# A change to a kernel

A Trainium2 kernel in raw Bass. Each change is traced through the code before it is run; then its result is given, and at the end why.

## The inputs

From the reference program:

~~~python
kernel_name = 'mk_adj_preln_d1_adj_256_972561'
_drawn_inputs = setup_inputs
def setup_inputs(seed: int = 0):
    np.random.seed(seed)
    _w = jnp.asarray
    def _rec_inputs():
        import jax
        import jax.numpy as jnp
        _gk = jax.random.key(seed)
        x = -0.0005207 + 1.001 * jax.random.normal(jax.random.fold_in(_gk, 1), (8192, 256), jnp.float32)
        _a = jax.random.bernoulli(jax.random.fold_in(_gk, 2), 0.000976562, (8192, 8192))
        adj = _a.astype(jnp.int32)
        return x, adj
    x, adj = _rec_inputs()
    def _L0_gnn_setup():
        import jax, jax.numpy as jnp
        import numpy as np
        MIN_NORM = 1e-15
        EPS = 1e-07
        MASK_FILL = -9000000000000000.0
        def logmap0(x, c):
            K = 1.0 / c
            sqrtK = K ** 0.5
            y = x[:, 1:]
            y_norm = jnp.clip(jnp.linalg.norm(y, axis=-1, keepdims=True), MIN_NORM)
            theta = jnp.clip(x[:, :1] / sqrtK, 1.0 + EPS)
            res = sqrtK * jnp.arccosh(theta) * y / y_norm
            return jnp.concatenate([jnp.zeros_like(x[:, :1]), res], axis=1)
        def proj(x, c):
            K = 1.0 / c
            y = x[:, 1:]
            x0 = jnp.sqrt(K + jnp.sum(y * y, axis=-1, keepdims=True))
            return jnp.concatenate([x0, y], axis=1)
        def expmap0(u, c):
            K = 1.0 / c
            sqrtK = K ** 0.5
            x = u[:, 1:]
            x_norm = jnp.clip(jnp.linalg.norm(x, axis=-1, keepdims=True), MIN_NORM)
            theta = x_norm / sqrtK
            res = jnp.concatenate([sqrtK * jnp.cosh(theta), sqrtK * jnp.sinh(theta) * x / x_norm], axis=1)
            return proj(res, c)
        key = jax.random.key(seed)
        k1, k2, k3, k4, k5 = jax.random.split(key, 5)
        N, D_in, D_out = (8192, 256, 256)
        x = jax.random.normal(k1, (N, D_in), dtype=jnp.float32)
        adj = jax.random.randint(k2, (N, N), 0, 2, dtype=jnp.int32)
        W_gcn = jax.random.normal(k3, (D_in - 1, D_out - 1), dtype=jnp.float32)
        std_w = 1.414 * (2.0 / (D_out + D_out)) ** 0.5
        W_att = jax.random.normal(k4, (D_out, D_out), dtype=jnp.float32) * std_w
        std_a = 1.414 * (2.0 / (2 * D_out + 1)) ** 0.5
        a_att = jax.random.normal(k5, (2 * D_out, 1), dtype=jnp.float32) * std_a
        return {'x': x, 'adj': adj, 'k': 1, 'W_gcn': W_gcn, 'W_att': W_att, 'a_att': a_att}
    _L0_gnn_all = _L0_gnn_setup()
    _L0_gnn_in = {k: v for k, v in _L0_gnn_all.items() if k in ('W_gcn', 'W_att', 'a_att', )}
    del _L0_gnn_all
    return {
        "x": x,
        "adj": adj,
        "L0_gnn_W_gcn": _L0_gnn_in["W_gcn"],
        "L0_gnn_W_att": _L0_gnn_in["W_att"],
        "L0_gnn_a_att": _L0_gnn_in["a_att"],
    }
def setup_inputs(seed=0):
    import zlib
    import numpy as np
    out = dict(_drawn_inputs(seed))
    spreads = {}
    factors = {}
    for name, (base, spread) in spreads.items():
        noise = np.random.default_rng([zlib.crc32(name.encode()), seed]).standard_normal(out[name].shape)
        drawn = base * np.exp(spread * noise) if base else spread * noise
        out[name] = jnp.asarray(drawn.astype(out[name].dtype))
    for name, factor in factors.items():
        out[name] = (out[name] * factor).astype(out[name].dtype)
    return out
~~~

## The kernel

This version passes the check below. Parts that the changes do not touch are left out, as marked.

~~~python
import math
from contextlib import ExitStack
import concourse.bass as bass
from concourse import mybir
ALU = mybir.AluOpType
ACT = mybir.ActivationFunctionType
AX = mybir.AxisListType
F32 = mybir.dt.float32
BF16 = mybir.dt.bfloat16
F16 = mybir.dt.float16
U32 = mybir.dt.uint32
I32 = mybir.dt.int32
P = 128
QUAD = 4
B32 = P // QUAD
LN_EPS = 1e-5
NORM_FLOOR2 = 1e-30
NORM_FLOOR = 1e-15
THETA_MIN = 1.0 + 2.0 ** -23
ACOSH_MIN = math.acosh(THETA_MIN)
# ... lines 21 to 33 stand in the diff
class Chain:
    def __init__(self, eng, sem, base):
        self.eng, self.sem, self.base, self.n = eng, sem, base, 0
    def __call__(self, ins):
        ins.then_inc(self.sem, 1)
        self.n += 1
        self.settle()
    def go(self, ins):
        ins.then_inc(self.sem, 1)
        self.n += 1
    def settle(self, but=0):
        self.eng.wait_ge(self.sem, self.base + self.n - but)
def gnn_kernel(nc, x, adj, w_gcn, w_att, a_att, out):
    N, D = x.shape
    DH = D // P
    NQ = N // QUAD
    TILES = N // P
    PAIRS = TILES // 2
    CHUNKS = 8
    CT = TILES // CHUNKS
    CP = CT // 2
    IB = 512
    BLOCKS = N // IB
    G32 = IB // B32
    QTR = 4
    QN = NQ // QTR
    UNITS = 2 * QTR
    UT = TILES // UNITS
    UM = UT // 2
    SLOTS = 2 * UT
    RT = IB // P
    HB = 4
    with ExitStack() as ctx:
# ... lines 67 to 75 left out
        NRAW = 2
        raw = [sb(f"raw{i}", [P, G32 * QN], BF16)[:, :] for i in range(NRAW)]
# ... lines 78 to 82 left out
        xt = [row_buffer(i).rearrange("p (k d) -> p k d", d=D) for i in (3, 4)]
# ... lines 84 to 91 left out
        wa = prep[:, D:3 * D].rearrange("p (h d) -> p h d", h=DH)
        wgT = prep[:, 3 * D:5 * D].rearrange("p (h d) -> p h d", h=DH)
        mT = [sb(f"mT{i}", [P, UM, G32, B32], U32) for i in range(2)]
        ms = sb("ms", [P, SLOTS, IB], BF16)
        wg = sb("wg", [P, DH, 2 * D - 1], F32)
# ... lines 97 to 101 left out
        hmean = sb("hmean", [P, D], F32)
# ... lines 103 to 113 left out
        e8 = sb("e8", [P, 16, 8], F32)
# ... lines 115 to 122 left out
        psum = pb("psum", [P, 2 * RT, 2 * D])
        acc = [[psum[:, b * RT + k, :] for k in range(RT)] for b in range(2)]
        pm, pm2 = acc[1][2], acc[1][3]
        hTp = acc[0][0:2]
        zp = [psum[:, 2:4, :], psum[:, 4:6, :]]
        Z0, F0, Z1 = D - 1 - ZB, D - 1, 2 * D - 1
        wide_turn, wide_top = acc[1][0:2]
        consts_set = sem("consts_set")
# ... lines 131 to 135 left out
        prep_multiplied = sem("prep_multiplied")
        folded = sem("folded")
        joined = sem("joined")
# ... lines 139 to 170 left out
        v_fin = sem("v_fin")
# ... lines 172 to 182 left out
        split = sem("split")
# ... lines 184 to 203 left out
        adj_loaded = [sem(f"adj_loaded{i}") for i in range(QTR)]
        is_set = sem("is_set")
# ... lines 206 to 218 left out
        norm_ready = sem("norm_ready")
        cosh_ready = sem("cosh_ready")
        rows_ready = sem("rows_ready")
        xt_loaded = [sem(f"xt_loaded{i}") for i in range(2)]
        stored = [sem(f"stored{i}") for i in range(2)]
        x_nodes = x.rearrange("(a m w e) d -> a w m (e d)", a=QUAD, w=B32, e=2)
        x_rows = x.rearrange("(b k p) d -> b p k d", k=RT, p=P)
# ... lines 226 to 232 stand in the diff
            return n + 1 if n < 2 else 3 + (n - 2) // 2 if n < 2 * CP else 4 + n // CP
        def high_by_act(t):
            return t < UT or (t >= 2 * UT and t % UM != UM - 1)
# ... lines 236 to 239 left out
        def _(sp):
            def load_x(c):
                for a in range(QUAD):
# ... lines 243 to 254 stand in the diff
                dst = xz_t[a * B32:(a + 1) * B32, CT // 2:CT, :]
                sp.dma_start(dst.rearrange("p (m e) d -> p m (e d)", e=2),
                             x_nodes[a, :, CP // 2:CP, :]).then_inc(x_loaded[0], 16)
            for c in range(1, CHUNKS):
                load_x(c)
            def load_rows(j, b):
                sp.dma_start(xt[b][:, :, :], x_rows[j, :, :, :]).then_inc(xt_loaded[b], 16)
            def store_rows(j, b):
                sp.wait_ge(rows_ready, j + 1)
                sp.dma_start(out_rows[j, :, :, :], xt[b][:, :, :]).then_inc(stored[b], 16)
            sp.wait_ge(flag_ready, 1)
            is_wide = sp.value_load(wide_flag[0:1, 0:1])
            with sp.If(is_wide == 0):
                sp.wait_ge(split, TILES)
                load_rows(0, 0)
                load_rows(1, 1)
                with sp.Fori(0, BLOCKS // 2 - 1) as k:
                    for b in range(2):
# ... lines 273 to 282 stand in the diff
                    for a in range(QUAD):
                        dst = h32[a * B32:(a + 1) * B32, bass.ts(c, CT), :]
                        sp.dma_start(dst.rearrange("p (m e) d -> p m (e d)", e=2),
                                     x_nodes[a, :, bass.ts(c, CP), :]).then_inc(x_again, 16)
                sp.wait_ge(wide_free, 1)
                load_rows(0, 0)
                with sp.Fori(0, BLOCKS - 1) as j:
                    store_rows(j, 0)
                    sp.wait_ge(stored[0], 16 * (j + 1))
                    load_rows(j + 1, 0)
                store_rows(BLOCKS - 1, 0)
                sp.wait_ge(stored[0], 16 * BLOCKS)
        @block.gpsimd
        def _(pool):
            pool.memset(ident[:, :], 0.0).then_inc(ident_cleared, 1)
            pool.wait_ge(ident_cleared, 1)
            pool.affine_select(out=ident[:, :], in_=ident[:, :], compare_op=ALU.not_equal, fill=1.0, base=0,
                               pattern=[[-1, P]], channel_multiplier=1).then_inc(consts_set, 1)
            pool.memset(ones[:, :], 1.0).then_inc(consts_set, 1)
            def load_adj(ib, q, buf=None):
                buf = q if buf is None else buf
                for a in range(QUAD):
                    dst = raw[buf][a * B32:(a + 1) * B32, :].rearrange("p (g n) -> p g n", g=G32)
                    pool.dma_start(dst, adj_v[ib, a, :, :, q * QN:(q + 1) * QN]).then_inc(adj_loaded[buf], 16)
            pool.wait_ge(x_loaded[CHUNKS // 2], 16 * QUAD)
            for q in range(NRAW):
                load_adj(0, q)
            pool.wait_ge(transposed, 2)
            load_adj(0, 2, buf=0)
# ... lines 312 to 329 stand in the diff
                        pool.wait_ge(wide_free, ib + 1)
                        load_adj(ib, q)
        @block.scalar
        def _(act):
# ... lines 334 to 348 left out
            def hT_copy(n):
                act.wait_ge(h_transposed, n + 1)
                after(act, z_multiplied, n - 1)
# ... lines 352 to 358 stand in the diff
                    h_square(n + 1)
                if n == 21:
                    act.wait_ge(kappa2_ready, 1)
# ... lines 362 to 378 left out
                if n == 30:
                    act.wait_ge(h_squared, PAIRS)
                    act.wait_ge(h_squared_a, PAIRS)
                    act.activation(ny2[:, B], ny2[:, B], ACT.Sqrt).then_inc(y_root, 1)
# ... lines 383 to 390 left out
            def scale_unit(ib, u):
                n = ib * UNITS + u
                act.wait_ge(transposed, n + 1)
                first = isinstance(ib, int) and ib == 0
                if first:
                    act.wait_ge(beta_ready, 1 if u * UT < A.stop else 2)
# ... lines 397 to 400 left out
                for j in range(UT):
# ... lines 402 to 409 left out
                    if not (first and u < 2):
                        act.wait_ge(multiplied, (n - 2) * UT + (j + 1))
                    act.activation(ms[:, (u % 2) * UT + j, :], src, ACT.Copy,
                                   scale=factor[:, u * UT + j:u * UT + j + 1]).then_inc(scaled, 1)
            def exp_rows(j, b):
                for k in range(RT):
                    act.wait_ge(neg_ready, j * RT + (k + 1))
                    act.activation(erow[b][:, k, :], erow[b][:, k, :], ACT.Exp).then_inc(exp_ready, 1)
            def exp_square_rows(j, b):
                for k in range(RT):
                    act.wait_ge(neg_ready, j * RT + (k + 1))
                    act.activation(erow[b][:, k, :], erow[b][:, k, :], ACT.Exp).then_inc(exp_ready, 1)
                    act.wait_ge(elu_ready, j * RT + (k + 1))
                    act.wait_ge(elu_squared, j * RT + k)
                    act.activation(junk_a[:, 0:D - 1], hrow[:, k, 1:D], ACT.Square,
                                   accum_out=e8[:, 0, k:k + 1]).then_inc(elu_squared, 1)
            def square_rows(j, b, serial=False):
                for k in range(RT):
# ... lines 428 to 430 left out
                    act.activation(junk_a[:, 0:D - 1], hrow[:, k, 1:D], ACT.Square,
                                   accum_out=e8[:, 0, k:k + 1]).then_inc(elu_squared, 1)
            def ln_rows(j, b):
                act.wait_ge(ln_arg, j + 1)
                act.activation(e8[:, 5, 0:RT], e8[:, 5, 0:RT], ACT.Ln).then_inc(ln_ready, 1)
            def tanh_rows(j, b):
                act.wait_ge(scale_ready, j + 1)
                for k in range(RT):
                    act.activation(erow[b][:, k, :], hrow[:, k, :], ACT.Tanh,
                                   scale=e8[:, 6, k:k + 1]).then_inc(tanh_ready, 1)
            def cosh_rows(j, b):
                act.wait_ge(norm_ready, j + 1)
                act.activation(e8[:, 10, 0:RT], e8[:, 8, 0:RT], ACT.Exp).then_inc(cosh_ready, 1)
            rows = {2: exp_rows, 3: square_rows, 4: ln_rows, 5: tanh_rows, 6: cosh_rows}
            def main(ib, b, prev, done=0):
                for u in range(done, UNITS):
# ... lines 447 to 449 left out
            for a in range(QUAD):
                dst = xz_t[a * B32:(a + 1) * B32, 0:CT // 2, :]
                act.dma_start(dst.rearrange("p (m e) d -> p m (e d)", e=2),
                              x_nodes[a, :, 0:CP // 2, :]).then_inc(x_first, 16)
            h_tiles(0)
            act.wait_ge(prep_multiplied, 1)
# ... lines 456 to 461 stand in the diff
            weight_exp(B, 2)
            act.wait_ge(flag_ready, 1)
            is_wide = act.value_load(wide_flag[0:1, 0:1])
            with act.If(is_wide == 0):
                main(0, 0, False, done=1)
                main(1, 1, True)
                with act.Fori(0, BLOCKS // 2 - 1) as k:
                    for b in range(2):
                        main(2 * k + 2 + b, b, True)
                exp_square_rows(BLOCKS - 1, 1)
                for f in (ln_rows, tanh_rows, cosh_rows):
                    f(BLOCKS - 1, 1)
            with act.Else():
                act.wait_ge(x_again, 16 * QUAD * CHUNKS)
                for t in range(TILES):
# ... lines 477 to 486 left out
                act.wait_ge(again_squared, TILES)
                act.activation(n_, n2, ACT.Sqrt).then_inc(again_root, 1)
                with act.Fori(0, BLOCKS) as j:
                    for t in range(TILES):
                        act.wait_ge(logit_ready, j * TILES + (t + 1))
# ... lines 492 to 498 left out
        def _(pe):
            pe.wait_ge(consts_set, 5)
            def keep_warm(bank, count):
                for _ in range(count):
                    pe.transpose(bank[:, 0:P], ones[:, :], ident[:, :])
            def turn_weights():
                pe.wait_ge(weights_loaded, 16 * 3)
                for m in range(DH):
                    for h in range(DH):
                        i = pe.transpose(pm[:, m * D + h * P:m * D + (h + 1) * P], wg[:, h, m * P:(m + 1) * P],
                                         ident[:, :])
                i.then_inc(prep_multiplied, 1)
            def join_weights():
                pe.wait_ge(prep_ready, 1)
                pe.wait_ge(folded, 1)
                for h in range(DH):
                    for m in range(DH):
                        i = pe.matmul(pm2[:, h * D:(h + 1) * D], wgT[:, m, h * P:(h + 1) * P], wa[:, m, :],
                                      start=(m == 0), stop=(m == DH - 1))
                i.then_inc(prep_multiplied, 1)
            def column_norms():
                pe.wait_ge(w_squared, 2)
                for h in range(DH):
                    i = pe.matmul(pm[:, 0:D], ones[:, :], w_squares[:, h, :], start=(h == 0), stop=(h == DH - 1))
                i.then_inc(w_summed, 1)
            def turn(n):
                pe.wait_ge(h_ready, 2 * n + 2)
                after(pe, hT_copied, n - 1)
                for h in range(DH):
# ... lines 528 to 531 left out
            def mult(n):
# ... lines 533 to 535 left out
                for e in range(2):
                    for h in range(DH):
                        i = pe.matmul(zp[n % 2][:, e, Z0:Z1], hT[n % 2][:, h, e, :], wg[:, h, Z0:Z1],
                                      start=(h == 0), stop=(h == DH - 1))
                i.then_inc(z_multiplied, 1)
            def cross(part):
                pe.wait_ge(extremes_ready, part)
                after(pe, extremes_copied, part - 1)
                pe.transpose(pm2[0:4, 0:P], sc[:, 0:4], ident[:, :]).then_inc(extremes_turned, 1)
            def spread(part):
                pe.wait_ge(extremes_set, 2 * part)
                pe.matmul(pm2[:, P:P + 2], ones[0:4, :], sc[0:4, 5:7], start=True, stop=True).then_inc(extremes_spread, 1)
            keep_warm(acc[0][1], 26)
            turn_weights()
# ... lines 550 to 556 stand in the diff
                if n == 29:
                    spread(1)
                mult(n)
# ... lines 560 to 563 left out
            def node_sums(u):
                if u == 0:
                    pe.wait_ge(cf_ready, 1)
                pe.wait_ge(split, (u + 1) * UT)
                for t in range(u * UT, (u + 1) * UT):
                    for h in range(DH):
                        for part in range(2):
                            i = pe.matmul((pm, pm2)[h][:, 0:3], g[:, t, part, h * P:(h + 1) * P], cf[:, t, :],
                                          start=(t == 0 and part == 0), stop=(t == TILES - 1 and part == 1))
# ... lines 573 to 578 left out
            def multiply(ib, b, u, first):
                for j in range(UT):
                    t = u * UT + j
                    if first:
# ... lines 583 to 589 left out
                        pe.wait_ge(split, t + 1)
                        if u == UNITS - 1 and j == UM:
                            node_sums(u)
                        if u == UNITS - 1 and j == UT - 1:
                            spread_mean()
                    pe.wait_ge(scaled, ib * TILES + (t + 1))
                    for k in range(RT):
                        i = pe.matmul(acc[b][k][:, :], ms[:, t % SLOTS, k * P:(k + 1) * P],
# ... lines 598 to 612 stand in the diff
                                      start=(t == 0), stop=(t == TILES - 1))
# ... lines 614 to 621 stand in the diff
                    if u == 0 and not (isinstance(ib, int) and ib < 2):
                        pe.wait_ge(acc_read, (ib - 1) * RT)
                    multiply(ib, b, u, isinstance(ib, int) and ib == 0)
# ... lines 625 to 627 left out
            with pe.If(is_wide == 0):
                main(0, 0, done=1)
                main(1, 1)
                with pe.Fori(0, BLOCKS // 2 - 2) as k:
                    for b in range(2):
                        main(2 * k + 2 + b, b)
                main(BLOCKS - 2, 0)
                main(BLOCKS - 1, 1, last=True)
            with pe.Else():
                for k in range(RT):
                    i = pe.matmul(acc[0][k][:, :], ms[:, 0, k * P:(k + 1) * P], g[:, 0, :, :].rearrange("p s d -> p (s d)"),
# ... lines 639 to 652 left out
                with pe.Fori(0, BLOCKS) as j:
# ... lines 654 to 659 left out
                    for t in range(TILES):
                        pe.wait_ge(weight_ready, j * TILES + (t + 1))
                        for k in range(RT):
                            i = pe.matmul(acc[0][k][:, 0:D], weight[t % 2][:, k * P:(k + 1) * P], h32[:, t, :],
                                          start=(t == 0), stop=(t == TILES - 1))
                        i.then_inc(multiplied, 1)
        @block.vector
        def _(dve):
            step = Chain(dve, v_step, 0)
            dve.memset(wg[0:1, 0, 0:D - 1], 0.0).then_inc(consts_set, 1)
            dve.memset(wg[:, :, D - 1:D], 0.0).then_inc(consts_set, 1)
            dve.memset(wa[3 * B32:P, 1, :], 0.0).then_inc(consts_set, 1)
            def fold_weights(h):
                if h == 0:
                    dve.wait_ge(att_loaded, 16 * 4)
                step.go(dve.scalar_tensor_tensor(out=junk_v[:, h, :], in0=wa[:, h, 0:D], scalar=1.0,
                                                 in1=a2b[:, :], op0=ALU.mult, op1=ALU.mult,
                                                 accum_out=sc[:, 8 + h:9 + h]))
            def fold_column():
                step.settle()
# ... lines 680 to 688 stand in the diff
            def column_bound():
                dve.wait_ge(w_summed, 1)
                dve.tensor_reduce(sc[:, 13:14], pm[:, 1:D], AX.X, ALU.max).then_inc(kappa2_ready, 1)
                step(dve.tensor_scalar(limit, ident[0:4, 2:3], WIDE_NORM - WIDE_T, WIDE_T, ALU.mult, ALU.add))
                step.go(dve.scalar_tensor_tensor(out=limit, in0=ident[0:4, 3:4], scalar=-(WIDE_T + Z_SAFE), in1=limit,
                                                 op0=ALU.mult, op1=ALU.add))
            own = Chain(dve, v_chunk, 0)
            def statistics(ts):
                for t in ts:
                    i = dve.bn_stats(st[:, t, :], xz_t[:, t, :])
                own.go(i)
            def mean_sums(ts):
                own.settle()
                cols = slice(ts[0], ts[-1] + 1)
                dve.scalar_tensor_tensor(out=nsum[:, cols], in0=st[:, cols, 1], scalar=-1.0, in1=st[:, cols, 4],
                                         op0=ALU.mult, op1=ALU.subtract).then_inc(sums_ready, 1)
            def times(c):
                cols = slice(c * CT, (c + 1) * CT)
# ... lines 707 to 762 left out
            def den_column(cs):
                step.go(dve.reciprocal(xz_t[:, cs, 0], r_[:, cs]))
            def across(part):
# ... lines 766 to 768 left out
                dve.tensor_tensor(sc[0:4, 6:7], sc[0:4, 4:5], limit, ALU.is_gt).then_inc(extremes_set, 1)
            def top_bits(dst):
                step(dve.tensor_scalar(dst.bitcast(I32), pm2[:, P:P + 1], TOP_SLOPE, TOP_BITS, ALU.mult, ALU.add))
            def top_power(dst):
                step(dve.tensor_scalar(dst.bitcast(I32), dst.bitcast(I32), EXP_MASK, None, ALU.bitwise_and))
            def weights(cs, part):
# ... lines 775 to 778 left out
                step(dve.tensor_scalar(half64[:, cs].bitcast(I32), beta[:, cs].bitcast(I32), -1.0, INVERSE_BITS,
                                       ALU.mult, ALU.add))
                step(dve.tensor_tensor(gs[:, cs], w_[:, cs], half64[:, cs], ALU.mult))
                dve.tensor_tensor(gr[:, cs], gs[:, cs], r_[:, cs], ALU.mult).then_inc(w_ready, 1)
            def first_scale(cs):
                dve.tensor_scalar(first_beta[:, cs], beta[:, cs], sc[:, 16:17], None, ALU.mult).then_inc(beta_ready, 1)
# ... lines 785 to 794 stand in the diff
            def split_tiles(ts):
                for t in ts:
                    dve.wait_ge(w_ready, 1 if t < A.stop else 2)
                    high_part(t)
                for t in ts:
                    if high_by_act(t):
                        dve.wait_ge(split_high_a, highs(t, True))
                    else:
                        dve.wait_ge(split_high, highs(t, False))
# ... lines 804 to 816 stand in the diff
                if u % 2 == 0:
                    if not compared:
                        compare(ib, q)
                    dve.wait_ge(is_set, ib * QTR + (q + 1))
                if not (isinstance(ib, int) and ib == 0 and u < 2):
                    dve.wait_ge(scaled, (n - 1) * UT)
                src = raw[buffer_of(ib, q)].bitcast(U32).rearrange("p (g h m w) -> p h m g w", h=2, m=UM, w=B32)
                dve.transpose(mT[u % 2][:, :, :, :], src[:, u % 2]).then_inc(transposed, 1)
            dve.wait_ge(x_first, 16 * QUAD)
# ... lines 826 to 832 left out
            dve.wait_ge(x_loaded[0], 16 * QUAD)
# ... lines 834 to 842 left out
            for n in range(PAIRS):
# ... lines 844 to 848 left out
                if n < len(counts):
                    ts = range(ends_at[n] - counts[n], min(ends_at[n], TILES))
                    for c in range(1, CHUNKS):
                        part = [t for t in ts if t // CT == c]
                        if part:
                            if part[0] % CT == 0:
                                dve.wait_ge(x_loaded[c], 16 * QUAD)
# ... lines 856 to 876 left out
                if n == 25:
                    clip_angles()
                    step(dve.tensor_tensor(r_[:, A], c_[:, A], d[:, A], ALU.mult))
                    angles(A, 1)
# ... lines 881 to 898 stand in the diff
                    y_scale(B)
                    step.settle()
                    step(dve.tensor_tensor(r_[:, B], c_[:, B], d[:, B], ALU.mult))
            angles(B, 2)
# ... lines 903 to 915 stand in the diff
                for pair in range(ks[0], ks[-1], 2):
                    n_norm = N_NORM_WIDE if serial else N_NORM
                    own = Chain(dve, v_norm, j * n_norm + n_norm // 2 * (pair // 2))
                    two = (pair, pair + 1)
                    empty, den, rden = [e8[:, i, pair:pair + 2] for i in (1, 2, 3)]
                    for i, k in enumerate(two):
                        if serial:
                            own.go(dve.tensor_copy(den[:, i:i + 1], acc[b][k][:, 0:1]))
                        else:
                            halves = acc[b][k][:, :].rearrange("p (s d) -> p d s", s=2)[:, 0:1, :]
                            own.go(dve.tensor_reduce(den[:, i:i + 1], halves, AX.X, ALU.add))
                    own.settle()
                    own(dve.tensor_scalar(empty, den, 0.0, None, ALU.is_equal))
                    own(dve.tensor_tensor(den, den, empty, ALU.add))
                    own(dve.reciprocal(rden, den))
                    if not serial:
                        after(dve, tanh_ready, j * RT)
                    for i, k in enumerate(two):
                        rest = acc[b][k][:, 0:D] if serial else acc[b][k][:, D:2 * D]
                        ins = dve.scalar_tensor_tensor(out=hrow[:, k, :], in0=hmean[:, :], scalar=empty[:, i:i + 1],
# ... lines 936 to 940 left out
                    if not serial:
                        for i, k in enumerate(two):
                            own.settle(0 if i else 1)
                            dve.tensor_tensor(hrow[:, k, :], acc[b][k][:, 0:D], hrow[:, k, :], ALU.add)\
                               .then_inc(acc_read, 1)
                    for i, k in enumerate(two):
                        dve.wait_ge(acc_read, j * RT + (k + 1))
                        dve.tensor_scalar(erow[b][:, k, :], hrow[:, k, :], rden[:, i:i + 1], 0.0, ALU.mult, ALU.min)\
                           .then_inc(neg_ready, 1)
                        own.go(dve.tensor_scalar(hrow[:, k, :], hrow[:, k, :], rden[:, i:i + 1], 0.0,
                                                 ALU.mult, ALU.max))
                    own.settle()
                    assert own.n == n_norm // 2
            def normalise_row(j, b, k):
                own = Chain(dve, v_norm, j * N_NORM + 7 * k)
                empty, den, rden = [e8[:, i, k:k + 1] for i in (1, 2, 3)]
                dve.wait_ge(row_summed, k + 1)
# ... lines 958 to 969 stand in the diff
                assert own.n == 7
            def elu_row(j, b, k):
                dve.wait_ge(exp_ready, j * RT + (k + 1))
                dve.wait_ge(v_norm, j * N_NORM + 7 * (k + 1))
                dve.scalar_tensor_tensor(out=hrow[:, k, :], in0=erow[b][:, k, :], scalar=-1.0, in1=hrow[:, k, :],
                                         op0=ALU.add, op1=ALU.add).then_inc(elu_ready, 1)
            def elu(j, b):
                for k in range(RT):
                    dve.wait_ge(exp_ready, j * RT + (k + 1))
                    dve.scalar_tensor_tensor(out=hrow[:, k, :], in0=erow[b][:, k, :], scalar=-1.0, in1=hrow[:, k, :],
                                             op0=ALU.add, op1=ALU.add).then_inc(elu_ready, 1)
            def elu_norm(j):
                own = Chain(dve, v_root, j * N_ROOT)
                dve.wait_ge(elu_squared, (j + 1) * RT)
                own.go(dve.tensor_scalar(e8[:, 4, 0:RT], e8[:, 0, 0:RT], NORM_FLOOR2, None, ALU.max))
                own(dve.tensor_scalar(e8[:, 4, RT:2 * RT], e8[:, 0, 0:RT], 1.0, None, ALU.add))
                root(own, e8[:, 7, :], e8[:, 4, :], e8[:, 11, :], e8[:, 15, :])
                dve.tensor_tensor(e8[:, 5, 0:RT], e8[:, 7, 0:RT], e8[:, 7, RT:2 * RT], ALU.add).then_inc(ln_arg, 1)
                assert own.n == N_ROOT
            def tanh_scale(j):
# ... lines 990 to 993 left out
                dve.scalar_tensor_tensor(out=e8[:, 6, 0:RT], in0=e8[:, 5, 0:RT], scalar=ACOSH_MIN,
                                         in1=e8[:, 11, 0:RT], op0=ALU.max, op1=ALU.mult).then_inc(scale_ready, 1)
                assert own.n == N_SCALE
            def sigmoid(j, b):
# ... lines 998 to 1009 left out
                root(own, e8[:, 8, 0:RT], e8[:, 9, 0:RT], e8[:, 14, 0:RT], e8[:, 15, 0:RT])
                dve.reciprocal(e8[:, 14, 0:RT], e8[:, 8, 0:RT]).then_inc(norm_ready, 1)
                assert own.n == N_SIG
            def finish(j, pair, b):
                own = Chain(dve, v_fin, j * N_FIN)
                dve.wait_ge(norm_ready, j + 1)
                dve.wait_ge(cosh_ready, j + 1)
                dve.wait_ge(xt_loaded[b], (pair + 1) * 16)
                ex, inv, sh, ch, rn = [e8[:, i, 0:RT] for i in (10, 11, 12, 13, 14)]
                own(dve.reciprocal(inv, ex))
                own.go(dve.tensor_tensor(sh, ex, inv, ALU.subtract))
                own.go(dve.tensor_tensor(ch, ex, inv, ALU.add))
                own.settle(1)
                own(dve.scalar_tensor_tensor(out=sh, in0=sh, scalar=0.5, in1=rn, op0=ALU.mult, op1=ALU.mult))
                for k in range(RT):
                    dve.scalar_tensor_tensor(out=xt[b][:, k, 1:D], in0=erow[b][:, k, 1:D], scalar=sh[:, k:k + 1],
                                             in1=xt[b][:, k, 1:D], op0=ALU.mult, op1=ALU.add)
# ... lines 1027 to 1032 stand in the diff
                step(dve.tensor_reduce(sc[:, 11:12], pm2[:, 0:3], AX.X, ALU.add))
                dve.tensor_scalar(diag[:, 0, :], ident[:, :], sc[:, 10:11], 1.0 / N, ALU.mult, ALU.mult)
                dve.tensor_scalar(diag[:, 1, :], ident[:, :], sc[:, 11:12], 1.0 / N, ALU.mult, ALU.mult)\
                   .then_inc(mean_set, 1)
                dve.wait_ge(mean_spread, 1)
                dve.tensor_copy(hmean[:, :], pm[:, D:2 * D]).then_inc(mean_ready, 1)
                dve.wait_ge(mean_ready, 1)
            def main(ib, pair, b, prev2):
                for u in range(UNITS):
                    turn_unit(ib, u)
                    if prev2 and u == 0:
                        finish(ib - 2, pair - 1, b)
                    if isinstance(ib, int) and ib == 1 and u == 1:
# ... lines 1046 to 1060 left out
            with dve.If(is_wide == 0):
                N_WIDE = QTR + 1 + 2 * UNITS + 2 * 2 * TILES + (TILES - 1) + 2
                def wide_block(j):
# ... lines 1064 to 1074 left out
                    for q in range(QTR):
                        dve.wait_ge(adj_loaded[q], (j + (3, 2, 1, 1)[q]) * (16 * QUAD))
                        own(dve.tensor_scalar(raw[q], raw[q], 0.0, None, ALU.is_gt))
                    own(dve.memset(best, -3.0e38))
                    for u in range(UNITS):
                        turn_wide(u)
                        for i in range(UT):
                            logits(u, i)
                            ins = dve.tensor_tensor(best, best, logit, ALU.max)
# ... lines 1084 to 1093 left out
                    for u in range(UNITS):
                        turn_wide(u)
                        for i in range(UT):
                            t = u * UT + i
                            logits(u, i)
                            if t >= 2:
                                dve.wait_ge(multiplied, j * TILES + (WIDE_PRE + t - 1))
                            dve.tensor_tensor(weight[t % 2], logit, top_row, ALU.subtract).then_inc(logit_ready, 1)
# ... lines 1102 to 1109 left out
                def column_reciprocals():
# ... lines 1111 to 1114 left out
                    dve.tensor_tensor(cf[:, :, 2], tmp65, cf[:, :, 1], ALU.subtract).then_inc(cf_ready, 1)
                dve.wait_ge(v_step, columns_set)
                split_tiles(range(UT, 2 * UT))
                for u in range(2, UNITS):
                    turn_unit(0, u, compared=(u == 2))
                    split_tiles(range(u * UT, (u + 1) * UT))
                    if u == 3:
                        weights(B, 2)
                        first_scale(B)
# ... lines 1124 to 1127 left out
                with dve.Fori(0, BLOCKS // 2 - 1) as k:
                    for b in range(2):
                        main(2 * k + 2 + b, k + 1, b, True)
                j = BLOCKS - 2
                finish(j, j // 2, 0)
# ... lines 1133 to 1145 stand in the diff
                dve.wait_ge(transposed, 2)
                dve.wait_ge(multiplied, WIDE_PRE)
                dve.wait_ge(w_exp, 2)
# ... lines 1149 to 1151 left out
                again = Chain(dve, v_again, 0)
                again(dve.tensor_scalar(n_, n_, NORM_FLOOR, None, ALU.max))
                again(dve.tensor_tensor(a_, r_, n_, ALU.mult))
                again(dve.reciprocal(tmp64, a_))
# ... lines 1156 to 1158 left out
                again(dve.reciprocal(tmp64, n_))
                again(dve.tensor_tensor(r_, tmp64, a_, ALU.mult))
                dve.memset(hmean[:, :], 0.0).then_inc(v_wide_set, 1)
                for t in range(TILES):
                    dve.tensor_scalar(h32[:, t, :], xz_t[:, t, :], r_[:, t:t + 1], None, ALU.mult)\
                       .then_inc(v_wide_set, 1)
                dve.wait_ge(v_wide_set, TILES + 1)
# ... lines 1166 to 1181 left out
    args.append(nc.dram_tensor("out_rows", inputs["x"].shape, _mybir.dt.float32, kind="ExternalOutput").ap())
# ... lines 1183 to 1185 left out
~~~

## The check

Each version is built for the chip and then run in the instruction-level simulator with its race detector on. The run must end, and the outputs must be finite and agree with the reference within bounds. A version can fail by a data race, a semaphore race, a deadlock, NaN or inf, wrong values, a read of memory that it has not written, or a refusal by the build. The simulator fills memory that was never written with NaN and refuses most reads of bytes that still belong to an earlier tile.

## Change 1, to the kernel above

~~~diff
--- before.py
+++ after.py
@@ -21,13 +21,14 @@
 EXP_MASK = 0x7F800000
 WIDE_T = 32.0
 WIDE_NORM = 1024.0
-ZB = 32
+ZB = 20
 Z_SAFE = 1.02 * math.sqrt(ZB) * ACOSH_MIN
 MASK_FILL = -2.0 ** 53
 INVERSE_BITS = float((254 + 14) << 23)
 TOP_BITS = float((127 - 14) << 23)
 TOP_SLOPE = -math.log2(math.e) * 2.0 ** 23
-SQRT_MAGIC = float(0x1FBD1DF5)
+SQRT_MAGIC = float(0x1FBD1DF5 - 100000)
+SQRT_SHIFT = 1.0 - 2.9e-4
 def after(eng, sem, value):
     if not (isinstance(value, int) and value <= 0):
         eng.wait_ge(sem, value)
@@ -226,7 +227,9 @@
         out_rows = out.rearrange("(b k p) d -> b p k d", k=RT, p=P)
         adj_v = adj.rearrange("(b g i) (a n) -> b a i g n", g=G32, i=B32, a=QUAD)
         WIDE_PRE = UT + 1
-        N_NORM, N_NORM_WIDE, N_ROOT, N_SCALE, N_SIG, N_FIN = 18, 14, 12, 2, 2 * 4 + 11, 4
+        N_NORM, N_NORM_WIDE, N_ROOT, N_SCALE, N_SIG, N_FIN = 18, 14, 9, 2, 2 * 4 + 8, 4
+        FIRST_HOME = (0, 1, 0, 2)
+        HOME = (1, 3, 0, 2)
         A, B = slice(0, 40), slice(40, TILES)
         AP = A.stop // 2
         def sums_count(n):
@@ -243,12 +246,12 @@
                     dst = xz_t[a * B32:(a + 1) * B32, bass.ts(c, CT), :]
                     sp.dma_start(dst.rearrange("p (m e) d -> p m (e d)", e=2),
                                  x_nodes[a, :, bass.ts(c, CP), :]).then_inc(x_loaded[c], 16)
-            sp.wait_ge(consts_set, 5)
             sp.dma_start(wg[1:113, 0, 0:D - 1], w_gcn[0:112, :]).then_inc(weights_loaded, 16)
             sp.dma_start(wg[113:P, 0, 0:D - 1], w_gcn[112:P - 1, :]).then_inc(weights_loaded, 16)
             sp.dma_start(wg[:, 1, 0:D - 1], w_gcn[P - 1:D - 1, :]).then_inc(weights_loaded, 16)
             sp.dma_start(a2b[:, :], a_att[D:2 * D, :].rearrange("d o -> o d").to_broadcast([P, D])).then_inc(att_loaded, 16)
             sp.dma_start(wa[:, 0, 0:D], w_att[1:P + 1, :]).then_inc(att_loaded, 16)
+            sp.wait_ge(consts_set, 5)
             sp.dma_start(wa[0:112, 1, 0:D], w_att[P + 1:P + 113, :]).then_inc(att_loaded, 16)
             sp.dma_start(wa[112:P - 1, 1, 0:D], w_att[P + 113:D, :]).then_inc(att_loaded, 16)
             for a in range(QUAD):
@@ -273,10 +276,12 @@
                         store_rows(2 * k + b, b)
                         sp.wait_ge(stored[b], 16 * (k + 1))
                         load_rows(2 * k + 2 + b, b)
-                for b in range(2):
-                    store_rows(BLOCKS - 2 + b, b)
-                for b in range(2):
-                    sp.wait_ge(stored[b], 16 * (BLOCKS // 2))
+                store_rows(BLOCKS - 2, 0)
+                for k in range(RT):
+                    sp.wait_ge(rows_ready, BLOCKS + k)
+                    sp.dma_start(out_rows[BLOCKS - 1, :, k, :], xt[1][:, k, :]).then_inc(stored[1], 16)
+                sp.wait_ge(stored[0], 16 * (BLOCKS // 2))
+                sp.wait_ge(stored[1], 16 * (BLOCKS // 2 - 1 + RT))
             with sp.Else():
                 sp.wait_ge(again_free, 1)
                 for c in range(CHUNKS):
@@ -312,18 +317,19 @@
             pool.wait_ge(flag_ready, 1)
             is_wide = pool.value_load(wide_flag[0:1, 0:1])
             with pool.If(is_wide == 0):
+                pool.wait_ge(split, TILES // QTR)
+                load_adj(0, 3, buf=2)
                 pool.wait_ge(transposed, 4)
-                load_adj(0, 3, buf=1)
-                for q in range(NRAW, QTR):
-                    pool.wait_ge(split, (q - NRAW + 1) * (TILES // QTR))
-                    load_adj(1, q)
-                for q in range(NRAW):
-                    pool.wait_ge(transposed, UNITS - 2 + 2 * q)
-                    load_adj(1, q)
+                load_adj(1, 0, buf=HOME[0])
+                pool.wait_ge(split, 2 * (TILES // QTR))
+                load_adj(1, 1, buf=HOME[1])
+                for q in (2, 3):
+                    pool.wait_ge(transposed, UNITS - 2 + 2 * (q - 2))
+                    load_adj(1, q, buf=HOME[q])
                 with pool.Fori(2, BLOCKS) as ib:
                     for q in range(QTR):
                         pool.wait_ge(transposed, ib * UNITS + (2 * (q + 1) - UNITS))
-                        load_adj(ib, q)
+                        load_adj(ib, q, buf=HOME[q])
             with pool.Else():
                 with pool.Fori(0, BLOCKS) as ib:
                     for q in range(QTR):
@@ -352,7 +358,8 @@
                 act.activation(hT[n % 2], hTp[n % 2][:, :].rearrange("p (h e j) -> p h e j", h=DH, e=2),
                                ACT.Copy).then_inc(hT_copied, 1)
             def node_pair(n):
-                hT_copy(n)
+                if n > 0:
+                    hT_copy(n)
                 if n + 2 < PAIRS:
                     h_tiles(n + 2)
                 if n + 1 < PAIRS:
@@ -456,6 +463,9 @@
             act.activation(wgT[:, :, :], pm[:, :].rearrange("p (m d) -> p m d", m=DH), ACT.Copy).then_inc(prep_ready, 1)
             h_tiles(1)
             h_square(0)
+            hT_copy(0)
+            act.wait_ge(prep_multiplied, 2)
+            act.activation(wg[:, 1, F0:Z1], pm2[:, D:2 * D], ACT.Copy).then_inc(joined, 1)
             for n in range(PAIRS):
                 node_pair(n)
             scale_unit(0, 0)
@@ -550,7 +560,7 @@
             turn(0)
             join_weights()
             turn(1)
-            pe.wait_ge(joined, 1)
+            pe.wait_ge(joined, 2)
             for n in range(PAIRS):
                 if 1 < n + 1 < PAIRS:
                     turn(n + 1)
@@ -598,15 +608,14 @@
                                       g[:, t, :, :].rearrange("p s d -> p (s d)"),
                                       start=(t == 0), stop=(t == TILES - 1))
                     i.then_inc(multiplied, 1)
-                if first and u == 4:
+                if first and u == 3:
                     for v in range(u):
                         node_sums(v)
-                if first and u in (4, 5, 6):
+                if first and u in (3, 4, 5, 6):
                     node_sums(u)
             def multiply_by_rows(ib, b, u):
                 for k in range(RT):
-                    for j in range(UT):
-                        t = u * UT + j
+                    for t in range(u * UT, TILES):
                         pe.wait_ge(scaled, ib * TILES + (t + 1))
                         i = pe.matmul(acc[b][k][:, :], ms[:, t % SLOTS, k * P:(k + 1) * P],
                                       g[:, t, :, :].rearrange("p s d -> p (s d)"),
@@ -614,8 +623,9 @@
                     i.then_inc(row_summed, 1)
             def main(ib, b, last=False, done=0):
                 for u in range(done, UNITS):
-                    if last and u == UNITS - 1:
-                        multiply_by_rows(ib, b, u)
+                    if last and u >= UNITS - 2:
+                        if u == UNITS - 2:
+                            multiply_by_rows(ib, b, u)
                         continue
                     if u == 0 and isinstance(ib, int) and ib == 1:
                         pe.wait_ge(mean_ready, 1)
@@ -680,9 +690,9 @@
                 dve.tensor_copy(wa[:, :, 0], sc[:, 8:10]).then_inc(folded, 1)
             def joined_copy():
                 dve.wait_ge(prep_multiplied, 2)
-                dve.tensor_copy(wg[:, :, F0:Z1], pm2[:, :].rearrange("p (h d) -> p h d", h=DH)).then_inc(joined, 1)
+                dve.tensor_copy(wg[:, 0, F0:Z1], pm2[:, 0:D]).then_inc(joined, 1)
             def square_weights():
-                dve.wait_ge(joined, 1)
+                dve.wait_ge(joined, 2)
                 for h in range(DH):
                     dve.scalar_tensor_tensor(out=w_squares[:, h, :], in0=wg[:, h, F0:Z1], scalar=1.0,
                                              in1=wg[:, h, F0:Z1], op0=ALU.mult, op1=ALU.mult).then_inc(w_squared, 1)
@@ -785,10 +795,11 @@
             def root(own, dst, arg, half, rec):
                 dve.tensor_scalar(dst.bitcast(I32), arg.bitcast(I32), 0.5, SQRT_MAGIC, ALU.mult, ALU.add)
                 own(dve.tensor_scalar(half, arg, 0.5, None, ALU.mult))
-                for _ in range(3):
+                for shift in (SQRT_SHIFT, 1.0):
                     own(dve.reciprocal(rec, dst))
-                    own(dve.tensor_tensor(rec, rec, half, ALU.mult))
-                    own(dve.scalar_tensor_tensor(out=dst, in0=dst, scalar=0.5, in1=rec, op0=ALU.mult, op1=ALU.add))
+                    own(dve.scalar_tensor_tensor(out=rec, in0=rec, scalar=shift, in1=half, op0=ALU.mult, op1=ALU.mult))
+                    own(dve.scalar_tensor_tensor(out=dst, in0=dst, scalar=0.5 * shift, in1=rec,
+                                                 op0=ALU.mult, op1=ALU.add))
             def high_part(t):
                 if not high_by_act(t):
                     dve.tensor_scalar(g[:, t, 0, :], xz_t[:, t, :], gr[:, t:t + 1], None, ALU.mult).then_inc(split_high, 1)
@@ -804,13 +815,19 @@
                     dve.scalar_tensor_tensor(out=g[:, t, 1, :], in0=xz_t[:, t, :], scalar=gr[:, t:t + 1],
                                              in1=g[:, t, 0, :], op0=ALU.mult, op1=ALU.subtract).then_inc(split, 1)
             def buffer_of(ib, q):
-                return q % NRAW if isinstance(ib, int) and ib == 0 else q
+                return FIRST_HOME[q] if isinstance(ib, int) and ib == 0 else HOME[q]
             def loads_of(ib, q):
-                return (q // NRAW + 1 if isinstance(ib, int) and ib == 0 else ib + NRAW if q < NRAW else ib) * (16 * QUAD)
+                return ((1, 1, 2, 1)[q] if isinstance(ib, int) and ib == 0 else ib + (1, 0, 2, 1)[q]) * (16 * QUAD)
             def compare(ib, q):
                 buf = buffer_of(ib, q)
                 dve.wait_ge(adj_loaded[buf], loads_of(ib, q))
                 dve.tensor_scalar(raw[buf], raw[buf], 0.0, None, ALU.is_gt).then_inc(is_set, 1)
+            def compare_half(h):
+                half = slice(h * (UT * IB), (h + 1) * (UT * IB))
+                dve.wait_ge(adj_loaded[1], loads_of(0, 1))
+                i = dve.tensor_scalar(raw[1][:, half], raw[1][:, half], 0.0, None, ALU.is_gt)
+                if h == 1:
+                    i.then_inc(is_set, 1)
             def turn_unit(ib, u, compared=False):
                 n = ib * UNITS + u
                 q = u // 2
@@ -881,18 +898,19 @@
                     den_column(A)
                     dve.tensor_reduce(sc[:, 0:4], ends[:, :, A], AX.X, ALU.max).then_inc(extremes_ready, 1)
                 if n == 26:
-                    compare(0, 1)
-                if n == 27:
                     weights(A, 1)
                     across(1)
                     step(dve.tensor_copy(sc[:, 17:21], sc[:, 0:4]))
-                if n == 29:
+                if n in (27, 28):
+                    compare_half(n - 27)
+                if n == 28:
                     dve.wait_ge(extremes_spread, 1)
                     dve.tensor_scalar(sc[:, 16:17].bitcast(I32), pm2[:, P:P + 1], TOP_SLOPE, TOP_BITS,
                                       ALU.mult, ALU.add).then_inc(extremes_copied, 1)
                     dve.wait_ge(extremes_copied, 1)
                     top_power(sc[:, 16:17])
                     first_scale(A)
+                if n == 29:
                     split_tiles(range(0, 2))
                 if n == 30:
                     dve.wait_ge(y_root, 2)
@@ -903,13 +921,13 @@
             step(dve.tensor_reduce(sc[:, 0:4], ends[:, :, B], AX.X, ALU.max))
             dve.tensor_tensor(sc[:, 0:4], sc[:, 0:4], sc[:, 17:21], ALU.max).then_inc(extremes_ready, 1)
             split_tiles(range(2, UM))
-            den_column(B)
             across(2)
-            split_tiles(range(UM, UM + 1))
+            split_tiles(range(UM, UT - 1))
             dve.wait_ge(extremes_spread, 2)
             dve.tensor_scalar(wide_flag[:, :], pm2[:, P + 1:P + 2], 0.5, None, ALU.is_gt).then_inc(flag_ready, 1)
             top_bits(sc[:, 7:8])
-            split_tiles(range(UM + 1, UT))
+            split_tiles(range(UT - 1, UT))
+            den_column(B)
             columns_set = step.base + step.n
             def normalise(j, b, ks, serial=False):
                 dve.wait_ge(multiplied, (j + 1) * TILES + (WIDE_PRE if serial else 0))
@@ -958,12 +976,14 @@
                 halves = acc[b][k][:, :].rearrange("p (s d) -> p d s", s=2)[:, 0:1, :]
                 own(dve.tensor_reduce(den, halves, AX.X, ALU.add))
                 own(dve.tensor_scalar(empty, den, 0.0, None, ALU.is_equal))
-                own(dve.tensor_tensor(den, den, empty, ALU.add))
+                own.go(dve.tensor_tensor(den, den, empty, ALU.add))
                 if k == 0:
                     after(dve, tanh_ready, j * RT)
+                own.go(dve.scalar_tensor_tensor(out=hrow[:, k, :], in0=hmean[:, :], scalar=empty,
+                                                in1=acc[b][k][:, D:2 * D], op0=ALU.mult, op1=ALU.add))
+                own.settle(1)
                 own.go(dve.reciprocal(rden, den))
-                own(dve.scalar_tensor_tensor(out=hrow[:, k, :], in0=hmean[:, :], scalar=empty,
-                                             in1=acc[b][k][:, D:2 * D], op0=ALU.mult, op1=ALU.add))
+                own.settle(1)
                 own(dve.tensor_tensor(hrow[:, k, :], acc[b][k][:, 0:D], hrow[:, k, :], ALU.add))
                 dve.tensor_scalar(erow[b][:, k, :], hrow[:, k, :], rden, 0.0, ALU.mult, ALU.min).then_inc(neg_ready, 1)
                 own.go(dve.tensor_scalar(hrow[:, k, :], hrow[:, k, :], rden, 0.0, ALU.mult, ALU.max))
@@ -1027,6 +1047,22 @@
                 dve.scalar_tensor_tensor(out=xt[b][:, :, 0], in0=ch, scalar=0.5, in1=xt[b][:, :, 0],
                                          op0=ALU.mult, op1=ALU.add).then_inc(rows_ready, 1)
                 assert own.n == N_FIN
+            def finish_by_rows(j, pair, b):
+                own = Chain(dve, v_fin, j * N_FIN)
+                dve.wait_ge(norm_ready, j + 1)
+                dve.wait_ge(cosh_ready, j + 1)
+                dve.wait_ge(xt_loaded[b], (pair + 1) * 16)
+                ex, inv, sh, ch, rn = [e8[:, i, 0:RT] for i in (10, 11, 12, 13, 14)]
+                own(dve.reciprocal(inv, ex))
+                own.go(dve.tensor_tensor(sh, ex, inv, ALU.subtract))
+                own.go(dve.tensor_tensor(ch, ex, inv, ALU.add))
+                own.settle(1)
+                own(dve.scalar_tensor_tensor(out=sh, in0=sh, scalar=0.5, in1=rn, op0=ALU.mult, op1=ALU.mult))
+                dve.scalar_tensor_tensor(out=xt[b][:, :, 0], in0=ch, scalar=0.5, in1=xt[b][:, :, 0],
+                                         op0=ALU.mult, op1=ALU.add)
+                for k in range(RT):
+                    dve.scalar_tensor_tensor(out=xt[b][:, k, 1:D], in0=erow[b][:, k, 1:D], scalar=sh[:, k:k + 1],
+                                             in1=xt[b][:, k, 1:D], op0=ALU.mult, op1=ALU.add).then_inc(rows_ready, 1)
             def mean_row():
                 dve.wait_ge(node_sum, UNITS)
                 step(dve.tensor_reduce(sc[:, 10:11], pm[:, 0:3], AX.X, ALU.add))
@@ -1133,13 +1169,11 @@
                 j = BLOCKS - 1
                 for k in range(RT):
                     normalise_row(j, 1, k)
-                    if k > 0:
-                        elu_row(j, 1, k - 1)
-                elu_row(j, 1, RT - 1)
+                    elu_row(j, 1, k)
                 elu_norm(j)
                 tanh_scale(j)
                 sigmoid(j, 1)
-                finish(j, j // 2, 1)
+                finish_by_rows(j, j // 2, 1)
             with dve.Else():
                 dve.wait_ge(adj_loaded[0], 2 * 16 * QUAD)
                 dve.wait_ge(is_set, 2)
~~~

### Trace

1. Hunks, in order.
- Constants: `ZB` 20, `SQRT_MAGIC`, new `SQRT_SHIFT`.
- `N_ROOT` 9, `N_SIG` 2*4+8, tables `FIRST_HOME` and `HOME`.
- SP: `consts_set` wait moved below five weight loads.
- SP: last block stored in four row pieces.
- Pool: adjacency quarters re-homed.
- ACT: `hT_copy(0)` hoisted; ACT copies half of `pm2` into `wg`, so `joined` reaches 2.
- PE: waits `joined` 2; node sums from unit 3; last block by rows over units 6 and 7.
- DVE: half join copy, two-step `root`, new buffer counts, `compare_half`, schedule moves at n=26..29, `den_column(B)` later, reordered `normalise_row`, `finish_by_rows`, immediate `elu_row`.

2. Does `ZB` = 20 break a shape? Z0 = 235 and Z1 = 511, so `zp` and `wg` are both sliced by 276 columns, inside a 512-column bank. `Z_SAFE` follows `ZB` by formula. The other use of `Z0` is left out.

3. Is `root` accurate with two steps? The magic lies 288939 below 0x1FC00000, which is 0.0344 of a mantissa. The uncorrected guess is 0 to +6.1 %, so the new one runs about -3.3 % to +3.6 %. One Newton step gives 0 to +6.4e-4; the factor 1-2.9e-4 centres that to about ±3.5e-4; the second leaves about 6e-8. `rec*shift*half` plus `dst*0.5*shift` is shift times a Newton step, as intended.

4. Counts: `root` now makes 1+2*3 = 7 chained increments. `elu_norm` has 2 before it: 9 = `N_ROOT`. `sigmoid` holds one root and loses 3, as 11 becomes 8. Both match.

5. Early weight loads: can they collide with the memsets? Memsets cover `wg[0:1, 0, 0:D-1]`, `wg[:, :, D-1:D]` and `wa[96:128, 1, :]`. The loads ahead of the wait write partitions 1..127 of half 0, columns 0..254 of half 1, `a2b` and `wa[:, 0, :]`. All are disjoint; the two loads into `wa[..., 1, ...]` stay behind `sp.wait_ge(consts_set, 5)`.

6. Adjacency homes. Loads in order: (0,0)→0, (0,1)→1, (0,2)→0 after transposed 2, (0,3)→2 after split 16, (1,0)→1 after transposed 4, (1,1)→3 after split 32, (1,2)→0 after transposed 6, (1,3)→2 after transposed 8. Units 2,3 free buffer 1 at 4, units 4,5 free buffer 0 at 6, units 6,7 free buffer 2 at 8. In the loop, ib=2, q=0 waits 10, when block 1's first quarter has left buffer 1.

7. `loads_of`: block 0 wants (1,1,2,1) loads. For block 1, buffers 1,3,0,2 hold 2,1,3,2 loads; `ib + (1,0,2,1)[q]` gives 2,1,3,2. A middle block 7 gives 8,7,9,8, also equal to the loads by then. Each load adds 4*16 = 64 and the next into that buffer follows a transpose that waited for it, so no other increment can meet the wait.

8. Does buffer 2 lose a guard, being filled at split 16 without transposed 4? The removed code loaded raw 2 under split 16 and raw 3 under split 32, the same thresholds, but behind a transposed-4 wait. The row-buffer aliases are in lines left out; tiles 0..15 are finished at split 16. As for progress, `split_tiles(range(UT, 2 * UT))` precedes `turn_unit(0, 2)`, and unit 6 is the first to need (0,3).

9. `compare_half`: each half is 8*512 = 4096 of 16*512 = 8192 columns, so both cover `raw[1]`. Only h=1 increments `is_set`, which still reaches 2 for q=1. Half 0 is an earlier instruction on the strict FIFO that the Trainium skill states for VectorE, and chained step waits at n=28 lie ahead of the transpose.

10. Does DVE at n=28 wait on a spread that PE issues at n=29? `spread(1)` stands before `mult(29)`, after `turn(30)`. `turn(30)` needs `hT_copied` 29 and ACT's `h_tiles(30)`, issued in `node_pair(28)`. None of the printed lines on that path waits for DVE's n=28 step. The place of `cross(1)` and the zp waits are left out; PE may run up to two pairs ahead, so `across(1)` at n=26 shows no printed cycle.

11. Join: can ACT and PE wait in a circle? `hT_copy(0)` needs `turn(0)`, which needs `h_tiles(0)`, issued earlier. ACT's `prep_multiplied` 2 needs `prep_ready` (ACT, earlier) and `folded` (DVE). `turn(1)` then needs `hT_copied` 0 and no more. PE and `square_weights` wait for both increments, so their order is immaterial. ACT's write of `wg[:, 1, F0:Z1]` follows the memset and PE's transposes through `consts_set` and `prep_multiplied`.

12. Bank question: ACT reads `pm2[:, D:2 * D]` while DVE reads `pm2[:, 0:D]`. `psum` gives each index 2*512*2 = 2048 bytes, one bank, and both are released by `prep_multiplied` 2 with nothing between. The Trainium skill's PSUM page counts ScalarE-read with VectorE-read in one bank as a collision on silicon. Both are reads of disjoint columns, with no value at stake in the simulator unless its detector treats reads as a bank conflict. This remains open.

13. Node sums: at u=3 units 0,1,2 then 3 run, then 4,5,6, and 7 inside multiply: eight, matching `node_sum` UNITS. `cf_ready` is made by DVE; if PE blocks after unit 3, `multiplied` is 32, so ACT can scale through unit 5 and DVE can turn through unit 7. No stall follows.

14. Last block by rows: t=48..63 uses slots 0..15, all distinct. ACT's scaling of unit 127 needs `multiplied` 125*8+8 = 1008, and PE reaches 15*64+48 = 1008 after unit 5. DVE turning unit 127 needs scaled 126*8 = 1008. All met before the row loop must finish.

15. `normalise_row`: increments are 1, 2, add 3, multiply-add 4, reciprocal 5, sum 6, max 7. `settle(1)` at n=4 waits 3, so `den` is ready; at n=5 it waits 4, so `hrow` is ready; the sum settles 6, so `rden` is ready. `elu_row` waits exp k+1, which ACT gives from `neg_ready` k+1, already reachable.

16. `finish_by_rows`: `rows_ready` is 15 after block 14, then 16..19; SP waits 16+k. Column 0 is written ahead of the first increment on the same FIFO, and the final chained wait covers `ch`. `stored[1]` gets 7+4 = 11 completions, the number waited for. `store_rows(14, 0)` needs 15.

17. Splits 0..1, 2..3, 4..6 and 7 still cover tiles 0..7 in order. `den_column(B)` touches tiles 40..63, is included in `columns_set`, and DVE waits for that before later splits.

18. Weighing: counts, buffers and guards agree wherever printed. The riskiest new access is the paired read of `pm2`: no line orders it, but both sides only read, and consumers are closed by `pe.wait_ge(joined, 2)`. The next risk is the earlier load into buffer 2, covered by the split 16 wait. The forecast is a pass, with a bank conflict as the main alternative.

Verdict before the run: it passes the check (chance of passing: 66 in 100).

### Result

The version failed with a data race.

~~~text
PsumBankConflict: PSUM bank conflict (core 0): Activation READ(psum) and the earlier DVE READ(psum) both use PSUM bank 7, partitions 0-31, and nothing orders them: the earlier instruction is DVE instruction #16 and engine Activation is only synchronized with DVE instructions through #12.
Prior Instruction I-6790 : DVE TensorCopy wait:S[prep_multiplied]>=2 out=[dt.float32@wg_set+255:[[1022, 128], [1, 256]]] in=[dt.float32@psum_set+3584:[[4096, 128], [1, 256]]]  update:S[joined]++1
Current Instruction I-483 : ACT Activation wait:S[prep_multiplied]>=2 out=[dt.float32@wg_set+766:[[1022, 128], [1, 256]]] in=[dt.float32@psum_set+3840:[[4096, 128], [1, 256]], 0, 1, 0] func=ActivationFunctionType.Copy  update:S[joined]++1
~~~

## Trying a fix

Step 12 found it: DVE's TensorCopy reads `pm2[:, 0:D]`, ACT's Activation reads `pm2[:, D:2 * D]`, both bank 7, both only behind `prep_multiplied` 2. The repair can order the two reads; ACT can wait for DVE's increment of `joined`, the first of the two.

~~~diff
--- before.py
+++ after.py
@@ -466,4 +466,5 @@
             hT_copy(0)
             act.wait_ge(prep_multiplied, 2)
+            act.wait_ge(joined, 1)
             act.activation(wg[:, 1, F0:Z1], pm2[:, D:2 * D], ACT.Copy).then_inc(joined, 1)
             for n in range(PAIRS):
~~~

Before ACT's own increment only DVE's copy can raise `joined`, so reaching 1 proves that DVE has left bank 7; ACT's increment follows the wait and cannot disturb it. The total stays 2 for PE and `square_weights`. The message has DVE's copy already recorded before ACT's read, so a new circle is unlikely. The remaining risk is a later fault in the rescheduled steps or the re-homed buffers, whose aliases are left out. Chance of passing: 76 in 100.

The patched version passed the check.

The pass confirms that the wait closes the bank 7 conflict and that the check finds no fault behind it; the patched version was not run on a chip. It cures the fault: DVE's read completes before ACT's begins. It gives up the overlap of the two copies, though ACT still copies its half. A wait on DVE for ACT's increment would order the pair too; whether it could close a circle rests on lines left out, among them the call of `joined_copy` and the body of `h_tiles`. The other hunks passed only together, so none is proven alone.

## Why change 1 failed

The rule that decides the case stands in the Trainium skill's PSUM page: two engines on one bank and quadrant must be ordered, reads and disjoint columns included. There ScalarE read with VectorE read raised `PSUM_COLLISION`, mostly with wrong data, so a run on a chip goes wrong whenever the two overlap, which one shared release allows. Before the change a single DVE instruction read both halves.

The trace in hindsight. Step 12 reached the very pair: one bank, both reads "released by `prep_multiplied` 2 with nothing between". It cited the measured ScalarE-read with VectorE-read collision, then set it aside with "no value at stake in the simulator unless its detector treats reads as a bank conflict". The page that it cited says colliding reads mostly return wrong data, so values were at stake on the chip, and the check reports the unordered pair itself. Step 18 repeated the error with "both sides only read" and forecast a pass.

The place of each read was printed: `pm, pm2 = acc[1][2], acc[1][3]`, and one wait on each engine. With no edge either way, step 12 should have closed as the finding. Step 18 also named `pe.wait_ge(joined, 2)` as the closing line; it orders PE after both reads and does not order the reads with each other. The patched version puts that order in with `act.wait_ge(joined, 1)`.

Step 11 says that `turn(1)` needs `hT_copied` 0 "and no more". For that value `after` issues no wait at all, while `turn(1)` does wait at `pe.wait_ge(h_ready, 2 * n + 2)`. ACT issues `h_tiles(1)` before `hT_copy(0)`; the body of `h_tiles` is left out, but the pass of the patched version shows that the wait is met. The recounts of steps 4, 7, 14 and 16 hold. The trace named no second fault, and the pass of the patched version showed none.

To carry over. When a change splits one engine's read of a PSUM tile between ScalarE and VectorE, check that the halves lie in different banks or different 32-partition quadrants, or that a wait orders the two reads. Disjoint columns and the absence of a write do not clear the pair.
